# A change to a kernel

A Trainium2 kernel in raw Bass. Each change is traced through the code before it is run; then its result is given, and at the end why.

## The inputs

The reference program's inputs, by name, type and shape:

~~~text
x: float32 [4, 1024, 256]
ctx_768: float32 [4, 77, 192]
mask_BxS2_bk0: bool [4, 77]
L0_xattn_ln_x_g: float32 [192]
L0_xattn_ln_x_b: float32 [192]
L0_xattn_ln_l_g: float32 [256]
L0_xattn_ln_l_b: float32 [256]
L0_xattn_qn_g: float32 [64]
L0_xattn_kn_g: float32 [64]
L0_xattn_Wq: float32 [256, 256]
L0_xattn_Wkv: float32 [512, 192]
L0_xattn_Wlkv: float32 [512, 256]
L0_xattn_Wo: float32 [256, 256]
L0_xattn_bo: float32 [256]
L0_ffn_gate_w: float32 [64, 256]
L0_ffn_gate_bias: float32 [64]
L0_ffn_w_gate: float32 [64, 256, 128]
L0_ffn_w_up: float32 [64, 256, 128]
L0_ffn_w_down: float32 [64, 128, 256]
~~~

## The kernel

This version passes the check below. Parts that the changes do not touch are left out, as marked.

~~~python
from contextlib import ExitStack
import numpy as np
import concourse.bass as bass
from concourse import mybir
F32 = mybir.dt.float32
F32R = mybir.dt.float32r
BF16 = mybir.dt.bfloat16
U32 = mybir.dt.uint32
I32 = mybir.dt.int32
U8 = mybir.dt.uint8
ALU = mybir.AluOpType
ACT = mybir.ActivationFunctionType
AX = mybir.AxisListType
P = 128
B, S, D = 4, 1024, 256
NCTX, DCTX = 77, 192
H, DH = 4, 64
PR = H // 2
TPB = S // P
QT = 4
QW = QT * P
NKT = TPB + 1
# ... lines 23 to 29 stand in the diff
I = 128
ROUTE_SCALE = 2.5
# ... lines 32 to 38 left out
SIDE = 3
RING = 8
PLANES = 3
# ... lines 42 to 48 stand in the diff
BY_QUERIES = ((B - 1, 1),)
def key_order(b):
    return (0, 1, 2, 3, 4, 5, 6, 7, TPB) if b == 0 else (4, 5, 6, 7, 0, 1, 2, 3, TPB)
COST = {"z": {"act": 0.6}, "ln_turn": {"pe": 0.25, "act": 0.95}, "qk": {"pe": 1.3, "act": 1.2}, "split": {"pool": 1.3},
# ... lines 53 to 56 left out
        "qb": {"pe": 0.9, "act": 1.2}, "residual": {"pool": 3.2}, "proj": {"pe": 0.9, "dve": 1.1}, "store": {},
        "hn_scale": {"dve": 0.7}, "hn": {"act": 0.6}, "hn_turn": {"pe": 0.25, "act": 0.4},
        "logits": {"pe": 0.45, "act": 0.25}, "gates": {"dve": 0.9}, "group_sums": {"dve": 2.2}, "groups": {"dve": 0.9},
# ... lines 60 to 67 stand in the diff
          "count", "pos", "slots", "slot_ids", "weights", "scale_weights")
CHOICE_TIME = {"gates": 0.9, "group_sums": 2.2, "groups": 0.85, "mask_groups": 1.4, "bar_groups": 0.45,
               "best": 0.75, "replace": 1.2, "chosen": 0.45, "count": 0.9, "pos": 0.9, "slots": 1.4, "slot_ids": 0.4,
               "weights": 1.2, "scale_weights": 0.65}
# ... lines 72 to 78 stand in the diff
PHASE = 2 * NKT * PR
KEY_PACE = 4
# ... lines 81 to 85 left out
class Plan:
    def __init__(self):
        self.tasks, self.steps, self.blocks = [], [], []
        self.slots, self.load, self.at, self.newest, self.last_scatter = {}, {}, {}, {}, 0
        order = [(b, x, pr) for b in range(B) for x in range(2) for pr in range(PR)]
# ... lines 91 to 97 left out
        for n, blk in enumerate(order[1:]):
# ... lines 99 to 112 left out
        for x, q, at in LAST_ROUTES:
            rows_made = self.row_tasks(B - 1, x, q, q + 2)
            if q:
                last = rows_made.index(("hn", B - 1, x, QT - 1)) + 1
# ... lines 117 to 123 left out
        for g in range(n_slots):
            n, kt = g // 2, g // 2 % NKT
# ... lines 126 to 131 left out
            if g % 2 and kt == NKT - 1:
                self.add("o_copy", *order[n // NKT])
        for g in sorted(self.slots):
# ... lines 135 to 141 stand in the diff
                    B - 1, 1, q, q + 1):
                self.add(*t)
        self.schedule()
    def fill(self, g, cost):
        for e, c in cost.items():
            at = g
            while c > 0:
                have = self.load.get((e, at), 0.0)
                part = min(c, max(SLOT - have, 0.0))
# ... lines 151 to 153 left out
    def put(self, t, first, after=(), room=ROOM):
        first = max([first, self.newest.get(t[0], first)] + [self.at[k] + hop for k, hop in after])
# ... lines 156 to 164 left out
    def chain(self, tasks, first, after=(), pace=0):
        for n, t in enumerate(tasks):
            self.put(t, first + int(pace * n), after)
# ... lines 168 to 174 stand in the diff
    def keys(self, b, first, free, pace):
        begin = max(first, self.at[("stats", b, STATS_PIECES - 1)] + 1 if b else first)
# ... lines 177 to 201 left out
    def maxima(self, blk, first, due):
        b, x, pr = blk
        halves = (0, 1) if b == 0 else (1, 0)
        tasks = [("max", b, x, pr, t, half) for half in halves for t in range(QT)]
# ... lines 206 to 208 left out
        pace = max(due - 3 - first, 0) / len(tasks)
        after = [(("neg", *self.last_blk), 1)] if first > 0 else []
        for n, t in enumerate(tasks):
            made = [(("k_turn", b, QT * t[5] + QT - 1) if t[0] == "max" else ("mask_ctx", b), 1),
                    (("q_turn", b, QT * x + QT - 1), 1)]
            self.put(t, first + int(pace * n), after + made, 1)
        self.put(("neg", *blk), first, [(tasks[-1], 1), (tasks[-2], 1)], 0)
        self.put(("qb", *blk), first, [(("neg", *blk), 1), (("ql", b, KEY_PAIRS - 2), 1)], 0)
        self.last_blk = blk
    def route(self, half, first):
# ... lines 219 to 225 stand in the diff
                self.slots.setdefault(first + n // 4, []).append(t)
            first += len(tasks) // 4
        first = max(first, self.last_scatter)
        pace = 1.0 if half < (B - 2, 1) and x else 0.5
# ... lines 230 to 252 left out
    def route_tasks(self, b, x):
        out = [t for tiles in NORMED.get((b, x), ((0, QT),)) for t in self.row_tasks(b, x, *tiles)]
        last = out.index(("hn", b, x, QT - 1))
        out[last + 1:last + 1] = [("store", b, x), ("residual", b, 1) if x == 0 else ("residual", b + 1, 0)]
        for part in CHOSEN.get((b, x), ((0, QT),)):
# ... lines 258 to 261 left out
    def needs(self, t):
        kind = t[0]
# ... lines 264 to 267 left out
        if kind in ("z", "ln_turn", "split", "qk", "v", "q_turn", "k_turn"):
# ... lines 269 to 345 left out
        elif kind in ("max", "max_ctx"):
# ... lines 347 to 365 left out
            yield "sp", 0.2, [("store", c, y, "sp", 4.0)] + [("hn", c, y, q, "act") for q in range(QT)] if b + x else []
            yield "pool", 3.1, [(*t, "sp", 4.2 if b + x else 40.0)]
# ... lines 368 to 375 stand in the diff
            yield "sp", 0.2, [("proj", *t[1:], q, "dve") for q in range(QT)]
        elif kind == "hn_scale":
            b, x, piece, q0, q1 = t[1:]
            c, y = (b, 0) if x else (b - 1, 1)
            yield "dve", 0.65, [("proj", b, x, q, "dve") for q in range(q0, q1)] + (
# ... lines 381 to 395 left out
        elif kind in CHOICE:
# ... lines 397 to 399 left out
            done = [(CHOICE[n - 1], *t[1:], "dve")] if n else [("logits", b, x, q, "act") for q in range(q0, q1)]
# ... lines 401 to 404 left out
            if kind == "pos":
                yield "pe", 0.15 * (q1 - q0), done
                done = done + [(*t, "pe")]
# ... lines 408 to 416 left out
        elif kind == "scores":
            n = self.step_no[t[1:]]
            b, x, pr, kt = t[1:]
            done = []
# ... lines 421 to 424 left out
            if kt == 0:
                done.append(("qb", b, x, pr, "act"))
                if x == 0:
                    done.append(("kv_done", b, "sp", 4.5) if pr == 0 or not b else ("o_copy", b - 1, 1, 1, "sp", 4.5))
            yield "pe", 0.93, done
            done = [(*t, "pe", -0.46)]
            if n >= NPR:
                done.append(("values", *self.steps[n - NPR], "pe"))
# ... lines 433 to 455 stand in the diff
        if t == ("stats", 1, 0):
            return [("neg", 0, 0, 0, "dve")]
# ... lines 458 to 468 left out
    def schedule(self):
        tasks = self.tasks
        self.block_no = {k: n for n, k in enumerate(self.blocks)}
# ... lines 472 to 474 left out
        self.logits = [t for t in tasks if t[0] == "logits"]
# ... lines 476 to 479 left out
        for n, t in enumerate(tasks):
            parts = list(self.needs(t))
            for e, time, done in parts:
                done = done + self.behind(t, e)
                if e == "pe" and t[0] in UNITS:
                    done = done + [(*k, -time) for other, _, need in parts if other == UNITS[t[0]][1] for k in need
# ... lines 486 to 491 left out
        self.order = {e: [] for e in ENGINES}
        banks = [None] * SIDE
        filled = 0
        self.units = []
        def ready(e, n, t, time, done):
# ... lines 497 to 504 left out
            if e == "pe" and t[0] in UNITS:
                for i in range(UNITS[t[0]][0]):
                    last = banks[(filled + i) % SIDE]
# ... lines 508 to 537 left out
def build(nc, a, out):
    with ExitStack() as ctx:
        def sem(name):
            return ctx.enter_context(nc.semaphore(name))
# ... lines 542 to 548 stand in the diff
                 "slots_made", "rows_made", "scattered0", "scattered1",
                 *[f"w_early{n}" for n in range(3)], *[f"w_loaded{n}" for n in range(W_BUFS)],
# ... lines 551 to 554 left out
def rsqrt(v, link, x, shifted, y, t, pieces=range(4)):
# ... lines 556 to 563 left out
def layernorm_stats(v, link, s, m, b, piece):
    eps_v, scale, scale2, half, shifted = (m[n] for n in ("st_v", "ln_s", "st_r", "st_t", "st_i"))
    mean, var = m["mv"][:, :, 0], m["mv"][:, :, 1]
    lat = slice(0, TPB)
    if piece < 3:
# ... lines 569 to 571 left out
        for j in range(3 * piece, 3 * piece + 3):
            src = m["xin"][:, j, :] if j < TPB else m["xctx"][:]
            rj = P if j < TPB else NCTX
            i = v.bn_stats(m["bn"][0:rj, j, :], src)
        link(i)
    elif piece == 3:
        for j in range(NKT):
            rj = P if j < TPB else NCTX
# ... lines 580 to 597 left out
def program(nc, a, out, slot_rows, sums, s, ctx):
    def sb(name, shape, dt=F32):
        return ctx.enter_context(nc.sbuf_tensor(name, shape, dt))
    with ExitStack() as first:
        def sb_first(name, shape, dt=F32):
            return first.enter_context(nc.sbuf_tensor(name, shape, dt))
# ... lines 604 to 609 left out
        probs = sb_first("probs", [P, NPR, 2, QW])
        oT = sb_first("oT", [P, PR, QW])
# ... lines 612 to 633 left out
    ones = sb("ones_b", [P, P], BF16)
    slot_base = sb("slot_base", [P, E])
# ... lines 636 to 642 stand in the diff
    xin = pool_mem[:, x_at:raw_at].rearrange("p (t d) -> p t d", t=TPB)
    xctx = sb("xctx", [NCTX, DCTX])
# ... lines 645 to 678 left out
    ps_o = ctx.enter_context(nc.psum_tensor("ps_o", [P, 2, QW], F32))
    ps_u = ctx.enter_context(nc.psum_tensor("ps_u", [P, SIDE, 512], F32))
    m = locals()
    def parts(t, count, size):
        return [t[:, size * n:size * (n + 1)] for n in range(count)]
    w_at = parts(pool_2, 8, 3 * D) + parts(K0_2, 5, 3 * D) + parts(Q1a_2, 2, 3 * D) + parts(QL1a_2, 1, 3 * D)
    w_at += parts(Q0_2, 2, 3 * D) + parts(QL0_2, 1, 3 * D) + parts(sq_2, 1, 3 * D) + parts(st_2, 2, 3 * D)
    w_at += parts(K1_2, 5, 3 * D) + parts(Kb_2, 5, 3 * D) + parts(probs_2, 2, 3 * D) + parts(Q1b_2, 2, 3 * D)
    w_at += parts(qbT1_2, 1, 3 * D) + parts(wqkv_lo_2, 2, 3 * D)
# ... lines 688 to 694 stand in the diff
    sum_at = [parts(K1_2, 2, size) + parts(Q0_2, 1, size) + parts(Q1a_2, 1, size),
              parts(pool_2, 3, size) + parts(Kb_2, 1, size), parts(K0_2, 2, size) + parts(Kb_2, 2, size)[1:]
              + parts(Q1b_2, 1, size)]
# ... lines 698 to 701 left out
    units, steps, blocks = plan.units, plan.steps, plan.blocks
    unit_no = {u: i for i, u in enumerate(units)}
    step_no = {u: i for i, u in enumerate(steps)}
    block_no = {u: i for i, u in enumerate(blocks)}
# ... lines 706 to 720 left out
    def bank(u):
        return ps_u[:, unit_no[u] % SIDE, :]
    def wait_full(eng, u):
        eng.wait_ge(s["unit_full"], unit_no[u] + 1)
    def wait_empty(eng, u):
        eng.wait_ge(s["emptied_" + owner(u)], emptied[unit_no[u]])
    def wait_block(eng, blk):
        eng.wait_ge(s["values_done"], NKT * (block_no[blk] + 1))
    def rows_of(j):
        return P if j < TPB else NCTX
    def queries(b, x):
        return (Q0, QL0) if x == 0 else (Q1[b % 2], QL1[b % 2])
    quarters = st[:].rearrange("p c a (g e) d -> p (c a g) (e d)", e=2).rearrange("p k (f d) -> p k f d", f=4)
    def of_block(b, x, n, k):
        return (k // 2, 2 * n + k % 2) if (b, x) in BY_QUERIES else (n, k)
    def raw_pairs(at):
        return raw[:, at % 2].rearrange("p c a (g e) d -> p (c a g) e d", e=2)
    def made(b, j, each=NKT, of=1):
# ... lines 739 to 755 left out
    with ExitStack() as inner, nc.Block() as block:
        inner.enter_context(nc.allow_non_contiguous_dma(reason="small constants"))
        @block.sync
        def _(sp):
            def fill_slots(half):
                mine = slice(half * E // 2, (half + 1) * E // 2)
                sp.dma_start(slot_rows.rearrange("(e p t) r -> p e (t r)", p=P, t=2)[:, mine, :],
                             empty.rearrange("p t r -> p (t r)").unsqueeze(1).to_broadcast([P, E // 2, 2 * ROW])
                             ).then_inc(s["filled"], 16)
# ... lines 765 to 863 left out
        def _(pool):
            n_pool = 0
            def link(ins):
                nonlocal n_pool
                n_pool += 1
                ins.then_inc(s["pool_step"], 1)
                pool.wait_ge(s["pool_step"], n_pool)
            link(pool.memset(ident[:], 0.0))
            pool.affine_select(out=ident[:], in_=ident[:], compare_op=ALU.not_equal, fill=1.0, base=0,
                               pattern=[[-1, P]], channel_multiplier=1).then_inc(s["const_made"], 1)
            pool.memset(rows[1][:], 0.0)
            link(pool.memset(empty, 0.0))
            pool.iota(empty[:, :, D:D + 1], pattern=[[P, 2], [0, 1]], base=NTOK, channel_multiplier=1,
                      allow_small_or_imprecise_dtypes=True).then_inc(s["empty_made"], 1)
            pool.wait_ge(s["empty_made"], 1)
# ... lines 879 to 886 stand in the diff
            pool.iota(slot_base[:], pattern=[[CAP, E]], base=1, channel_multiplier=0,
                      allow_small_or_imprecise_dtypes=True)
            pool.iota(token_id[:], pattern=[[P, TPB]], base=0, channel_multiplier=1,
                      allow_small_or_imprecise_dtypes=True).then_inc(s["const_made"], 1)
            pool.wait_ge(s["w_split"], 1)
            pool.tensor_tensor(wqkv[1][:], wqkv_raw, wqkv[0][:].bitcast(F32), ALU.subtract).then_inc(s["w_split"], 1)
            def scatter(b, x, q, k):
                n = part_no[(b, x, q)]
                if k == 0:
# ... lines 896 to 898 left out
                    pool.wait_ge(s["filled"], 16 * FILLS)
# ... lines 900 to 905 left out
            for t in plan.order["pool"]:
# ... lines 907 to 920 left out
                elif kind == "split":
# ... lines 922 to 927 left out
                    pool.tensor_tensor(low, whole, high.bitcast(F32), ALU.subtract).then_inc(s["split_made"], 1)
                elif kind == "norm_q":
                    b, pair = t[1:]
# ... lines 931 to 937 stand in the diff
                    b, pair = t[1:]
                    at = KEY_PAIRS * b + pair
                    mine = keys_of(pair)
# ... lines 941 to 944 left out
                elif kind == "ql":
# ... lines 946 to 950 left out
                    if b > x:
                        wait_full(pool, ("qb", b - 1 - x, x, PR - 1, 1))
                    for i in range(2):
                        mine = slice(PR * i, PR * (i + 1))
# ... lines 955 to 979 left out
        def _(pe):
# ... lines 981 to 984 left out
            for t in plan.order["pe"]:
# ... lines 986 to 1039 left out
                elif kind == "max":
                    b, x, n, k, half = t[1:]
# ... lines 1042 to 1045 left out
                    for i in range(2):
                        free_bank((*t, i))
                        pe.matmul(bank((*t, i))[:, :], queries(b, x)[0][:, 2 * pr + i, tile * P:(tile + 1) * P],
                                  K[b % 2][:, 2 * pr + i, half * 512:(half + 1) * 512], start=True, stop=True
                                  ).then_inc(s["unit_full"], 1)
                elif kind == "max_ctx":
# ... lines 1052 to 1056 left out
                    for k in range(QT):
                        pr, tile = of_block(b, x, n, k)
                        for i in range(2):
                            part = slice(DH * i, DH * (i + 1))
                            ins = pe.matmul(bank((*t, i))[:, k * NCP:(k + 1) * NCP],
                                            queries(b, x)[0][part, 2 * pr + i, tile * P:(tile + 1) * P],
                                            K[b % 2][part, 2 * pr + i, S:NK], start=(k == 0), stop=(k == QT - 1),
                                            skip_group_check=True)
                            if k == QT - 1:
                                ins.then_inc(s["unit_full"], 1)
                elif kind == "qb":
                    b, x, pr = t[1:]
                    pe.wait_ge(s["neg_made"], 2 * PR * b + PR * x + pr + 1)
                    pe.wait_ge(s["ql_made"], (KEY_PAIRS - 1) * (b + 1))
                    for hh in range(2):
# ... lines 1072 to 1076 left out
                        i.then_inc(s["unit_full"], 1)
                elif kind == "scores":
                    b, x, pr, kt = t[1:]
                    n = step_no[t[1:]]
                    rk = rows_of(kt)
                    if kt == 0:
                        wait_empty(pe, ("qb", b, x, pr, 1))
# ... lines 1084 to 1090 stand in the diff
                        if u >= NSC:
                            pe.wait_ge(s["probs_made"], u - NSC + 1)
                        if (b, x) in BY_QUERIES:
                            for e in range(2):
                                h, mine = 2 * hh + e, slice(2 * P * e, 2 * P * (e + 1))
# ... lines 1096 to 1098 left out
                                i = pe.matmul(dst[:, mine], Kb[:, h, kt * P:kt * P + rk],
                                              qbT[block_no[(b, x, pr)] % 2][:, hh, mine], start=False, stop=(e == 1),
                                              skip_group_check=True)
# ... lines 1102 to 1107 left out
                elif kind == "values":
                    b, x, pr, kt = t[1:]
                    n = step_no[t[1:]]
# ... lines 1111 to 1138 stand in the diff
                        i = pe.matmul(bank(t)[:, 0:D], oT[:, pr, tile * P:(tile + 1) * P], wo[:, pr, :],
                                      start=(pr == 0), stop=(pr == PR - 1))
                    i.then_inc(s["unit_full"], 1)
                elif kind == "hn_turn":
# ... lines 1143 to 1146 left out
                    i.then_inc(s["unit_full"], 1)
                elif kind == "logits":
# ... lines 1149 to 1153 left out
                    i.then_inc(s["unit_full"], 1)
                elif kind == "pos":
                    n = pos_units.index(t)
                    if n == 0:
                        pe.wait_ge(s["const_made"], 2)
                    pe.wait_ge(s["sel_made"], n + 1)
                    first, end = t[3:]
                    for tile in range(first, end):
                        dst = bank(t)[:, tile * E:(tile + 1) * E]
                        pe.matmul(dst, tri[:], selb[:, tile, :], start=(tile == first), stop=False,
                                  skip_group_check=True)
                        i = pe.matmul(dst, ones[:], carry[:, tile, :], start=False, stop=(tile == end - 1),
                                      skip_group_check=True)
                    i.then_inc(s["unit_full"], 1)
# ... lines 1168 to 1209 left out
        def _(act):
            act.wait_ge(s["wqkv_in"], 16 * 3)
            act.activation(wqkv[0][:], wqkv_raw, ACT.Copy).then_inc(s["w_split"], 1)
            for t in plan.order["act"]:
# ... lines 1214 to 1216 left out
                if kind == "z":
                    b, j = t[1:]
                    at = made(b, j)
                    rj, w = rows_of(j), (D if j < TPB else DCTX)
# ... lines 1221 to 1227 left out
                    act.activation(z[0:rj, at % 2, 0:w], src, ACT.Identity, scale=ln_s[0:rj, j:j + 1],
                                   bias=ln_nb[0:rj, j:j + 1]).then_inc(s["z_made"], 1)
                elif kind == "ln_turn":
                    b, j = t[1:]
                    at = made(b, j)
                    rj = rows_of(j)
# ... lines 1234 to 1238 left out
                    if b and plan.split(*before):
                        act.wait_ge(s["split_made"], split_no(*before) + 1)
# ... lines 1241 to 1244 left out
                    for c in range(2):
                        i = act.activation(ln_slot(at)[0:w, c, 0:rj], bank(t)[0:w, c * P:c * P + rj], ACT.Identity,
                                           scale=g_[:, c:c + 1], bias=b_[:, c:c + 1])
                    i.then_inc(s["emptied_act"], 1)
                elif kind == "qk":
                    b, j = t[1:]
                    rj = rows_of(j)
# ... lines 1252 to 1259 left out
                    act.activation(raw[0:rj, pair % 2, c0:2, key_order(b).index(j) % 2].rearrange("p c h d -> p c (h d)"),
                                   src.rearrange("p (c d) -> p c d", d=D), ACT.Copy)
                    act.activation(sq[0:rj, at % 2, H * c0:2 * H, :], src, ACT.Square).then_inc(s["emptied_act"], 1)
                elif kind == "v":
                    b, j = t[1:]
# ... lines 1265 to 1273 stand in the diff
                    act.wait_ge(s["normed"], at + 1)
                    if at:
# ... lines 1276 to 1281 left out
                    mine = of_tiles(pair)
                    act.activation(quarters[:, mine, 0:4:3, :], raw_pairs(at)[:, mine], ACT.Copy
                                   ).then_inc(s["hi_made"], 1)
                elif kind == "q_turn":
# ... lines 1286 to 1288 left out
                    if b and j == 0:
                        wait_block(act, (b - 1, 0, PR - 1))
                    act.activation(dst[:, :, at * P:(at + 1) * P], bank(t).rearrange("p (h q) -> p h q", h=H), ACT.Copy
                                   ).then_inc(s["emptied_act"], 1)
                elif kind == "k_turn":
                    b, j = t[1:]
                    rj = rows_of(j)
                    act.activation(K[b % 2][:, :, j * P:j * P + rj],
                                   bank(t).rearrange("p (h q) -> p h q", h=H)[:, :, 0:rj], ACT.Copy
                                   ).then_inc(s["emptied_act"], 1)
                elif kind == "qb":
                    b, x, pr = t[1:]
                    n = block_no[(b, x, pr)]
                    if n >= 2:
                        wait_block(act, blocks[n - 2])
                    for hh in range(2):
                        wait_full(act, (*t, hh))
                        act.activation(qbT[n % 2][:, hh, :], bank((*t, hh))[0:VW, :], ACT.Copy
                                       ).then_inc(s["emptied_act"], 1)
                elif kind == "scores":
                    b, x, pr, kt = t[1:]
                    n = step_no[t[1:]]
                    if n >= NPR:
# ... lines 1312 to 1318 stand in the diff
                    for hh in range(2):
                        u = 2 * n + hh
                        act.wait_ge(s["scores_full"], u + 1)
                        if kt < TPB:
                            act.activation(probs[:, n % NPR, hh, :], ps_s[:, u % NSC, :], ACT.Exp
                                           ).then_inc(s["probs_made"], 1)
                        else:
                            act.activation(probs[0:rk, n % NPR, hh, :], ps_s[0:rk, u % NSC, :], ACT.Exp,
                                           bias=mask_bias[:, b:b + 1]).then_inc(s["probs_made"], 1)
                elif kind == "o_copy":
                    b, x, pr = t[1:]
                    n = block_no[t[1:]]
# ... lines 1331 to 1346 stand in the diff
                    if tile == plan.normed_with(b, x, tile)[0]:
                        act.wait_ge(s["hn_scaled"], scaled_no[plan.normed_with(b, x, tile)[0], b, x] + 1)
                    if tile == 0:
                        if b == 0:
                            act.wait_ge(s["filled"], 16 * FILLS)
                        else:
                            act.wait_ge(s[f"scattered{x}"], HALF_SCATTERS * b)
                    act.activation(rows[x][:, tile, 0:D], xres[:, tile, :], ACT.Identity,
                                   scale=c_y[:, tile:tile + 1], bias=c_nb[:, tile:tile + 1]).then_inc(s["hn_made"], 1)
                elif kind == "hn_turn":
# ... lines 1357 to 1361 left out
                    act.activation(hnT[:, n % 2, :, :], bank(t)[:, 0:2 * P].rearrange("p (c q) -> p c q", c=2),
                                   ACT.Copy).then_inc(s["emptied_act"], 1)
                elif kind == "logits":
# ... lines 1365 to 1367 left out
                    act.activation(th[:, tile, :], bank(t)[:, 0:E], ACT.Tanh, scale=0.5
                                   ).then_inc(s["emptied_act"], 1)
            def copy(e):
# ... lines 1371 to 1373 left out
                act.activation(xT[e % 2], ps_x[:, e % 2, :, :], ACT.Copy).then_inc(s["turned_copied"], 1)
# ... lines 1375 to 1387 left out
        def _(v):
            n_vec = 0
            def link(ins):
                nonlocal n_vec
                n_vec += 1
                ins.then_inc(s["vec_step"], 1)
                v.wait_ge(s["vec_step"], n_vec)
            v.memset(carry[:], 0.0)
            v.memset(g4[:], 3e38)
            v.memset(mv[:], 1.0)
            for piece in range(STATS_PIECES):
# ... lines 1399 to 1405 stand in the diff
            v.tensor_scalar(masked[:], kept[:], 0.0, None, ALU.is_equal).then_inc(s["mask_made"], 1)
            n_part = 0
            for t in plan.order["dve"]:
# ... lines 1409 to 1427 left out
                elif kind == "rs":
                    b, pair, piece = t[1:]
                    at = KEY_PAIRS * b + pair
                    r, y, half, shifted = (norms(k, at, pair) for k in (rs_v, rs_y, rs_t, rs_i))
# ... lines 1432 to 1439 left out
                elif kind == "max":
                    b, x, pr, tile, half = t[1:]
                    for i in range(2):
                        wait_full(v, (*t, i))
                        v.tensor_reduce(mp[:, i, tile, half:half + 1], bank((*t, i))[:, :], AX.X, ALU.max
                                        ).then_inc(s["emptied_vec"], 1)
                elif kind == "mask_ctx":
                    b = t[1]
# ... lines 1448 to 1454 stand in the diff
                    link(v.tensor_tensor(ctx_first, first_key.to_broadcast(by_head),
                                         masked[:, b, :].unsqueeze(1).to_broadcast(by_head), ALU.mult))
                    link(v.tensor_tensor(ctx_keys, ctx_keys.bitcast(F32), kept[:, b, :].unsqueeze(1).to_broadcast(by_head),
                                         ALU.mult))
                    v.tensor_tensor(ctx_keys, ctx_keys.bitcast(F32), ctx_first, ALU.add).then_inc(s["ctx_masked"], 1)
                elif kind == "max_ctx":
                    for i in range(2):
                        wait_full(v, (*t, i))
                        v.tensor_reduce(mp[:, i, :, 2:3], bank((*t, i))[:, 0:QT * NCP].rearrange("p (q k) -> p q k", q=QT),
                                        AX.X, ALU.max).then_inc(s["emptied_vec"], 1)
                elif kind == "neg":
# ... lines 1466 to 1469 left out
                    if (b, x) in BY_QUERIES:
                        i = v.tensor_scalar(queries(b, x)[1][:, :, 2 * pr:2 * pr + 2, DH].rearrange(
                            "p (g i) t -> p g i t", i=2), mx[:].rearrange("p i (g t) -> p g i t", g=PR), -1.0, None, ALU.mult)
                    else:
# ... lines 1474 to 1491 stand in the diff
                    v.tensor_tensor(xres[:, tile, :], xres[:, tile, :], bank(t)[:, 0:D], ALU.add
                                    ).then_inc(s["emptied_vec"], 1)
# ... lines 1494 to 1496 left out
                elif kind == "hn_scale":
                    b, x, piece, q0, q1 = t[1:]
                    mine = slice(q0, q1)
# ... lines 1500 to 1507 left out
                elif kind == "gates":
                    n_part += 1
                    wait_empty(v, ("logits", b, x, tiles.stop - 1))
# ... lines 1511 to 1658 left out
~~~

## The check

Each version is built for the chip and then run in the instruction-level simulator with its race detector on. The run must end, and the outputs must be finite and agree with the reference within bounds. A version can fail by a data race, a semaphore race, a deadlock, NaN or inf, wrong values, a read of memory that it has not written, or a refusal by the build. The simulator fills memory that was never written with NaN and refuses most reads of bytes that still belong to an earlier tile.

## Change 1, to the kernel above

~~~diff
--- before.py
+++ after.py
@@ -23,7 +23,9 @@
 NCP = NCTX + 1
 NK = S + NCP
 VW = DH + 1
-VP = 3 * DH
+VP = 2 * DH
+QD = 32
+HQ = QW // 2
 NSC = 3
 E, TOPK, G, TG, CAP = 64, 8, 8, 4, 256
 EG = E // G
@@ -42,7 +44,7 @@
 JOIN_PARTS = 4
 W_FREE = (16, 22, 39)
 W_BUFS = W_FREE[-1]
-NPR = 2
+NPR = 3
 KEY_PAIRS = (NKT + 1) // 2
 NORMED = {(B - 1, 0): ((0, 2), (2, 4)), (B - 1, 1): ((0, 2), (2, 3), (3, 4))}
 CHOSEN = {(B - 1, 0): ((0, 2), (2, 4))}
@@ -60,8 +62,8 @@
         "mask_groups": {"dve": 1.4}, "bar_groups": {"dve": 0.45}, "best": {"dve": 0.9},
         "replace": {"dve": 1.2}, "chosen": {"dve": 0.45}, "count": {"dve": 0.8}, "pos": {"pe": 0.6, "dve": 0.9},
         "slots": {"dve": 1.5}, "slot_ids": {"dve": 0.4}, "weights": {"dve": 1.2}, "scale_weights": {"dve": 0.65},
-        "scat": {"pool": 1.3}, "scale": {"dve": 2.3}, "lag": {}}
-SCORES, VALUES, COPIES = {"pe": 0.95, "act": 1.2}, {"pe": 1.75}, {"act": 2.4}
+        "scat": {"pool": 1.3}, "lag": {}, "recip": {"dve": 1.85}, "spread": {"pe": 0.9, "dve": 1.0}}
+SCORES, VALUES, COPIES = {"pe": 0.95, "act": 1.2}, {"pe": 1.5}, {"act": 1.05}
 SLOT = 2.4
 STATS_PIECES = 9
 CHOICE = ("gates", "group_sums", "groups", "mask_groups", "bar_groups", "best", "replace", "chosen",
@@ -72,7 +74,7 @@
 ENGINES = ("pe", "act", "dve", "pool", "sp")
 UNITS = {"ln_turn": (1, "act"), "qk": (1, "act"), "v": (1, "act"), "q_turn": (1, "act"), "k_turn": (1, "act"),
          "max": (2, "dve"), "max_ctx": (2, "dve"), "qb": (2, "act"), "proj": (1, "dve"), "hn_turn": (1, "act"),
-         "logits": (1, "act"), "pos": (1, "dve")}
+         "logits": (1, "act"), "pos": (1, "dve"), "spread": (1, "dve")}
 PATIENCE = 0.3
 FILLS = 5
 HALF_SCATTERS = 16 * QT * TOPK
@@ -135,7 +137,7 @@
             if g >= n_slots:
                 for t in self.slots[g]:
                     self.add(*t)
-        for t in [("scale", *order[-1], q) for q in range(2)]:
+        for t in (("recip", *order[-1]), ("spread", *order[-1])):
             self.add(*t)
         for q in (2, 3):
             for t in self.row_tasks(B - 1, 1, q, q + 1) + [("store", B - 1, 1)] * (q == 3) + self.choice_tasks(
@@ -168,7 +170,7 @@
             after = [(t, 0 if n + 1 < len(tasks) and set(COST[tasks[n + 1][0]]) == set(COST[t[0]]) else 1)]
         return after
     def scales(self, blk, first):
-        self.chain([("scale", *blk, q) for q in range(2)], first + 1, pace=2)
+        self.chain([("recip", *blk), ("spread", *blk)], first + 1, pace=1)
     def stats(self, b, first):
         self.put(("x_next", b), first, [(("z", b - 1, TPB), 1)])
         self.chain([("stats", b, n) for n in range(STATS_PIECES)], first, [(("x_next", b), 4)])
@@ -219,7 +221,7 @@
         b, x = half
         tasks = self.route_tasks(b, x)
         if half < (B - 2, 1):
-            self.chain(tasks, first, [(("scale", b, x, PR - 1, 1), 1)])
+            self.chain(tasks, first, [(("spread", b, x, PR - 1), 1)])
             first = self.at[tasks[-1]] + 1
         else:
             for n, t in enumerate(tasks):
@@ -368,8 +370,8 @@
         elif kind == "proj":
             b, x, q = t[1:]
             c, y = (b, 0) if x else (b - 1, 1)
-            yield "pe", 0.88, [("scale", b, x, q // 2, q % 2, "dve")] if (b, x) in BY_QUERIES else [
-                ("scale", b, x, pr, q // 2, "dve") for pr in range(PR)]
+            yield "pe", 0.88, [("spread", b, x, q // 2, "dve")] if (b, x) in BY_QUERIES else [
+                ("spread", b, x, pr, "dve") for pr in range(PR)]
             yield "dve", 1.15, [(*t, "pe"), ("residual", b, x, "pool")] + (
                 [("hn_scale", c, y, 3, *self.normed_with(c, y, QT - 1), "dve")] if b + x else [])
         elif kind == "store":
@@ -433,23 +435,26 @@
             yield "act", 1.2, done
         elif kind == "values":
             b, x, pr, kt = t[1:]
-            done = [("scores", *t[1:], "act", -0.6)]
+            done = [("scores", *t[1:], "act")]
             n = self.block_no[t[1:4]]
             if kt == 0 and n:
                 done.append(("o_copy", *self.blocks[n - 1], "act"))
-            yield "pe", 1.75, done
+            yield "pe", 1.5, done
         elif kind == "o_copy":
             n = self.block_no[t[1:]]
             done = [("values", *t[1:], NKT - 1, "pe")]
             if n:
-                done += [("scale", *self.blocks[n - 1], q, "dve") for q in range(2)]
+                done.append(("spread", *self.blocks[n - 1], "pe"))
                 if t[3] == 0:
                     done.append(("proj", *self.blocks[n - 1][:2], QT - 1, "pe"))
-            yield "act", 2.4, done
+            yield "act", 1.05, done
             if t[2:] == (1, 1) or t[1:] == (B - 1, 0, PR - 1):
                 yield "sp", 0.3, [("values", *t[1:], NKT - 1, "pe")]
-        elif kind == "scale":
-            yield "dve", 2.35, [("o_copy", *t[1:4], "act")]
+        elif kind == "recip":
+            yield "dve", 1.85, [("o_copy", *t[1:], "act")]
+        elif kind == "spread":
+            yield "pe", 0.9, [("recip", *t[1:], "dve")]
+            yield "dve", 1.0, [(*t, "pe")]
     def behind(self, t, e):
         if t == ("residual", 0, 0) and e == "pool":
             return [("qb", 0, 0, 0, "act")]
@@ -542,7 +547,7 @@
         slot_rows = nc.dram_tensor("slot_rows", [E * CAP, ROW], F32).ap()
         sums = [nc.dram_tensor(f"sum{n}", [NTOK + DUMP, D], F32).ap() for n in range(1, PLANES)]
         names = ["x_loaded", "ctx_loaded", "wqkv_in", "wkvx_in", "qk_g_in", "misc_in", "mask_loaded", "mask_made", "ctx_masked",
-                 "const_made", "empty_made", "pads_made", "filled", "vec_step", "pool_step", "stats_done", "z_made", "split_made", "w_split", "unit_full",
+                 "const_made", "empty_made", "pads_made", "ones_made", "gam_made", "recip_made", "filled", "vec_step", "pool_step", "stats_done", "z_made", "split_made", "w_split", "unit_full",
                  "emptied_act", "emptied_vec", "squares_summed", "rs_made", "normed", "hi_made", "lo_made", "ql_made",
                  "kb_copied0", "kb_copied1", "neg_made", "scores_full", "probs_made", "values_done",
                  "o_copied", "o_scaled", "xres_loaded", "xres_based", "x2_stored", "hn_scaled", "hn_made", "sel_made",
@@ -636,7 +641,8 @@
     token_id = sb("token_id", [P, TPB])
     x_at, raw_at = PR * NKT * VP, PR * NKT * VP + TPB * D
     V = [pool_mem[:, 0:x_at].rearrange("p (g t d) -> p g t d", g=PR, t=NKT), V1[:]]
-    den = sb("den", [P, QW])
+    rden = sb("rden", [P, HQ])
+    ones_q, spread = sb("ones_q", [P, QD]), sb("spread", [P, 2, P])
     staged = probs[:].rearrange("p n h q -> p (n h q)")
     wqkv_raw = staged[:, 0:2 * 3 * D].rearrange("p (c d) -> p c d", c=2)
     qk_g = staged[:, 2 * 3 * D:2 * 3 * D + 2 * DH]
@@ -688,7 +694,8 @@
     xr = parts(wqkv_2, 2, 2 * ROW) + parts(wkvx_2, 1, 2 * ROW) + parts(rows0_2, 2, 2 * ROW)
     xr += parts(rows1_2, 2, 2 * ROW) + parts(qbT0_2, 1, 2 * ROW)
     xr = [k.rearrange("p (t r) -> p t r", t=2) for k in xr]
-    y_out = [k.rearrange("p (t d) -> p t d", t=2) for k in parts(V1_2, 6, 2 * D) + parts(oT_2, 2, 2 * D)]
+    y_out = [k.rearrange("p (t d) -> p t d", t=2) for k in parts(V1_2, 4, 2 * D) + parts(oT_2, 2, 2 * D) + parts(
+        probs_2[:, 2 * 3 * D:], 2, 2 * D)]
     xT = [k.rearrange("p (c q) -> p c q", c=2) for k in parts(QL1b_2, 2, 2 * CAP)]
     silu, hid = parts(xres_2, 4, CAP)[0:2], parts(xres_2, 4, CAP)[2:4]
     size = NTOK // P // JOIN_PARTS * D
@@ -879,8 +886,16 @@
             link(pool.memset(Kb[DH:VW, :, :].bitcast(F32), 1.0))
             link(pool.memset(K[1][:, :, NK - 1:NK].bitcast(F32), 0.0))
             pool.memset(K[0][:, :, NK - 1:NK].bitcast(F32), 0.0).then_inc(s["pads_made"], 1)
-            for v_ in V:
-                pool.memset(v_[:, :, :, DH:2 * DH], 1.0).then_inc(s["pads_made"], 1)
+            pool.memset(ones_q[:], 1.0)
+            link(pool.memset(spread[:], 0.0))
+            for h in range(2):
+                for c in range(2):
+                    k = DH * h + QD * c
+                    i = pool.memset(spread[k:k + 1, c, DH * h:DH * (h + 1)], 1.0)
+                    if (h, c) != (1, 1):
+                        link(i)
+            i.then_inc(s["ones_made"], 1)
+            pool.wait_ge(s["ones_made"], 1)
             link(pool.memset(ones[:], 1.0))
             pool.affine_select(out=tri[:], in_=ones[:], compare_op=ALU.is_gt, fill=0.0, base=0, pattern=[[1, P]],
                                channel_multiplier=-1)
@@ -931,7 +946,7 @@
                     at = KEY_PAIRS * b + pair
                     mine = raw[:, at % 2, 0].rearrange("p a h d -> p (a h) d")
                     if at == 0:
-                        pool.wait_ge(s["pads_made"], 2)
+                        pool.wait_ge(s["gam_made"], 1)
                     pool.tensor_tensor(mine, mine, gam[:].unsqueeze(1).to_broadcast(
                         [P, 2 * H, DH]), ALU.mult).then_inc(s["normed"], 1)
                 elif kind == "lo":
@@ -1084,7 +1099,7 @@
                         if x == 0:
                             pe.wait_ge(s[f"kb_copied{pr}"], 32 * (b + 1))
                             if b == 0:
-                                pe.wait_ge(s["pads_made"], 2)
+                                pe.wait_ge(s["pads_made"], 1)
                     for hh in range(2):
                         h, u = 2 * pr + hh, 2 * n + hh
                         dst = ps_s[0:rk, u % NSC, :]
@@ -1111,28 +1126,41 @@
                     rk = rows_of(kt)
                     if kt == 0:
                         if n == 0:
-                            pe.wait_ge(s["pads_made"], 4)
+                            pe.wait_ge(s["ones_made"], 1)
                         else:
                             pe.wait_ge(s["o_copied"], block_no[(b, x, pr)])
-                    for hh in range(2):
-                        pe.wait_ge(s["probs_made"], 2 * n + hh + 1)
-                        if (b, x) in BY_QUERIES:
-                            for e in range(2):
-                                mine = slice(2 * P * e, 2 * P * (e + 1))
-                                i = pe.matmul(ps_o[:, e, 2 * P * hh:2 * P * (hh + 1)],
-                                              V[b % 2][0:rk, hh, kt, DH * e:DH * e + P], probs[0:rk, n % NPR, hh, mine],
-                                              start=(kt == 0 and hh == 0), stop=(kt == NKT - 1 and hh == 1),
-                                              skip_group_check=True)
-                            continue
-                        i = pe.matmul(ps_o[:, hh, :], V[b % 2][0:rk, pr, kt, DH * hh:DH * hh + P],
-                                      probs[0:rk, n % NPR, hh, :], start=(kt == 0), stop=(kt == NKT - 1))
+                    pe.wait_ge(s["probs_made"], 2 * n + 2)
+                    first, last = kt == 0, kt == NKT - 1
+                    p_ = probs[0:rk, n % NPR]
+                    if (b, x) in BY_QUERIES:
+                        for hh in range(2):
+                            for g in range(4):
+                                pe.matmul(ps_o[QD * g:QD * (g + 1), 0, HQ * hh:HQ * (hh + 1)],
+                                          V[b % 2][0:rk, hh, kt, QD * g:QD * (g + 1)],
+                                          p_[:, hh, HQ * (g // 2):HQ * (g // 2 + 1)], start=(first and hh == 0),
+                                          stop=(last and hh == 1), skip_group_check=True)
+                    else:
+                        for g in range(4):
+                            pe.matmul(ps_o[QD * g:QD * (g + 1), 0, :], V[b % 2][0:rk, pr, kt, QD * g:QD * (g + 1)],
+                                      p_[:, g // 2, :], start=first, stop=last, skip_group_check=True)
+                    for g in range(4):
+                        hh, part = (g % 2, g // 2) if (b, x) in BY_QUERIES else (g // 2, g % 2)
+                        i = pe.matmul(ps_o[QD * g:QD * (g + 1), 1, 0:HQ], ones_q[0:rk, :],
+                                      p_[:, hh, HQ * part:HQ * (part + 1)], start=first, stop=last, skip_group_check=True)
                     i.then_inc(s["values_done"], 1)
+                elif kind == "spread":
+                    pe.wait_ge(s["recip_made"], block_no[t[1:]] + 1)
+                    for c in range(2):
+                        i = pe.matmul(bank(t)[:, HQ * c:HQ * (c + 1)], spread[:, c, :], rden[:], start=(c == 0),
+                                      stop=(c == 1), skip_group_check=True)
+                    i.then_inc(s["unit_full"], 1)
                 elif kind == "proj":
                     b, x, tile = t[1:]
-                    if (b, x) in BY_QUERIES:
-                        pe.wait_ge(s["o_scaled"], 2 * block_no[(b, x, tile // 2)] + tile % 2 + 1)
+                    pr, part = (tile // 2, tile % 2) if (b, x) in BY_QUERIES else (PR - 1, tile // 2)
+                    if part == 0:
+                        pe.wait_ge(s["o_scaled"], block_no[(b, x, pr)] + 1)
                     else:
-                        pe.wait_ge(s["o_scaled"], 2 * block_no[(b, x, PR - 1)] + tile // 2 + 1)
+                        wait_empty(pe, ("spread", b, x, pr))
                     if (b, x, tile) == (0, 0, 0):
                         pe.wait_ge(s["misc_in"], 16 * 4)
                     for pr in range(PR):
@@ -1265,9 +1293,7 @@
                     rj = rows_of(j)
                     if j == key_order(b)[0] and b >= 2:
                         wait_block(act, (b - 2, 1, PR - 1))
-                    v_pairs = V[b % 2].rearrange("p g t (k d) -> p g t k d", d=DH)
-                    act.activation(v_pairs[0:rj, :, j, 0:3:2, :], bank(t)[0:rj, 0:D].rearrange(
-                        "p (g k d) -> p g k d", g=PR, k=2), ACT.Copy).then_inc(s["emptied_act"], 1)
+                    act.activation(V[b % 2][0:rj, :, j, :], bank(t)[0:rj, 0:D].rearrange("p (g d) -> p g d", g=PR), ACT.Copy).then_inc(s["emptied_act"], 1)
                 elif kind == "hi":
                     b, pair = t[1:]
                     at = KEY_PAIRS * b + pair
@@ -1312,7 +1338,7 @@
                         act.wait_ge(s["values_done"], n - NPR + 1)
                     if n == 0:
                         act.wait_ge(s["w_split"], 2)
-                        act.wait_ge(s["pads_made"], 4)
+                        act.wait_ge(s["gam_made"], 1)
                     if b == 0 and kt == TPB:
                         act.wait_ge(s["mask_made"], 1)
                     rk = rows_of(kt)
@@ -1331,17 +1357,14 @@
                     wait_block(act, t[1:])
                     if pr == 0 and n:
                         wait_full(act, ("proj", *blocks[n - 1][:2], QT - 1))
+                    if (b, x) in BY_QUERIES:
+                        act.activation(oT[:, :, HQ * pr:HQ * (pr + 1)],
+                                           ps_o[:, 0, :].rearrange("p (g q) -> p g q", g=PR), ACT.Copy)
+                    else:
+                        act.activation(oT[:, pr, :], ps_o[:, 0, :], ACT.Copy)
                     if n:
-                        act.wait_ge(s["o_scaled"], 2 * n)
-                    for hh in range(2):
-                        mine, other = slice(DH * hh, DH * (hh + 1)), slice(DH * (1 - hh), DH * (2 - hh))
-                        if (b, x) in BY_QUERIES:
-                            act.activation(oT[mine, :, 2 * P * pr:2 * P * (pr + 1)],
-                                           ps_o[mine, hh, :].rearrange("p (g q) -> p g q", g=PR), ACT.Copy)
-                        else:
-                            act.activation(oT[mine, pr, :], ps_o[mine, hh, :], ACT.Copy)
-                        i = act.activation(den[mine, :], ps_o[other, hh, :], ACT.Copy)
-                    i.then_inc(s["o_copied"], 1)
+                        wait_full(act, ("spread", *blocks[n - 1]))
+                    act.activation(rden[:], ps_o[:, 1, 0:HQ], ACT.Copy).then_inc(s["o_copied"], 1)
                 elif kind == "hn":
                     b, x, tile = t[1:]
                     if tile == plan.normed_with(b, x, tile)[0]:
@@ -1399,7 +1422,7 @@
                 layernorm_stats(v, link, s, m, 0, piece)
             v.wait_ge(s["qk_g_in"], 16)
             v.scalar_tensor_tensor(gam[:], qk_g[:, 0:DH], DH ** -0.5, qk_g[:, DH:2 * DH], ALU.mult, ALU.mult
-                                   ).then_inc(s["pads_made"], 1)
+                                   ).then_inc(s["gam_made"], 1)
             v.wait_ge(s["mask_loaded"], 32)
             v.tensor_scalar(mask_bias[:], mask_u8[:], BIG, -BIG, ALU.mult, ALU.add)
             link(v.memset(kept[:, :, NCTX:NCP], 0))
@@ -1448,7 +1471,7 @@
                     wait_empty(v, ("k_turn", b, TPB))
                     wait_empty(v, ("k_turn", b, 0))
                     if b == 0:
-                        v.wait_ge(s["pads_made"], 2)
+                        v.wait_ge(s["pads_made"], 1)
                         v.wait_ge(s["mask_made"], 1)
                     ctx_keys, first_key = K[b % 2][:, :, S:NK], K[b % 2][:, :, 0:1].bitcast(F32)
                     by_head = (P, H, NCP)
@@ -1474,18 +1497,20 @@
                         i = v.tensor_scalar(queries(b, x)[1][:, 2 * pr:2 * pr + 2, :, DH:VW], mx[:].unsqueeze(3), -1.0,
                                             None, ALU.mult)
                     i.then_inc(s["neg_made"], 1)
-                elif kind == "scale":
-                    b, x, pr, half = t[1:]
-                    mine = slice(2 * P * half, 2 * P * (half + 1))
-                    v.wait_ge(s["o_copied"], block_no[t[1:4]] + 1)
-                    if (b, x) in BY_QUERIES:
-                        tile = 2 * pr + half
-                        sums_ = den[:].rearrange("p (g q) -> p g q", g=PR)[:, :, half * P:(half + 1) * P]
-                        out_ = oT[:, :, tile * P:(tile + 1) * P]
-                    else:
-                        sums_, out_ = den[:, mine], oT[:, pr, mine]
-                    link(v.reciprocal(sums_, sums_))
-                    v.tensor_tensor(out_, out_, sums_, ALU.mult).then_inc(s["o_scaled"], 1)
+                elif kind == "recip":
+                    v.wait_ge(s["o_copied"], block_no[t[1:]] + 1)
+                    v.reciprocal(rden[:], rden[:]).then_inc(s["recip_made"], 1)
+                elif kind == "spread":
+                    b, x, pr = t[1:]
+                    wait_full(v, t)
+                    for half in range(2):
+                        if (b, x) in BY_QUERIES:
+                            tile = 2 * pr + half
+                            by_ = bank(t).rearrange("p (g q) -> p g q", g=PR)[:, :, half * P:(half + 1) * P]
+                            out_ = oT[:, :, tile * P:(tile + 1) * P]
+                        else:
+                            by_, out_ = bank(t)[:, HQ * half:HQ * (half + 1)], oT[:, pr, HQ * half:HQ * (half + 1)]
+                        v.tensor_tensor(out_, out_, by_, ALU.mult).then_inc(s["emptied_vec" if half else "o_scaled"], 1)
                 elif kind == "proj":
                     b, x, tile = t[1:]
                     v.wait_ge(s["xres_based"], QT * (2 * b + x) + tile + 1)
~~~

### Trace

1. Hunks in order.
- `VP` 192 to 128; new `QD` 32, `HQ` 256; `NPR` 2 to 3 (`probs` grows).
- Plan: `scale` replaced by `recip` and `spread`; `spread` becomes a `ps_u` unit owned by dve; costs and `needs` follow.
- New semaphores `ones_made`, `gam_made`, `recip_made`.
- `den` replaced by `rden` [128,256]; new `ones_q` [128,32], `spread` [128,2,128]; `y_out` takes 4 parts of `V1_2` and 2 of `probs_2[:, 1536:]`.
- Pool: ones columns of V dropped; `ones_q` and `spread` filled; the `pads_made` wait of `norm_q` becomes `gam_made`; the `pads_made` waits on PE and DVE recounted.
- PE `values`: column tiles of 32 into `ps_o` bank 0, sums into bank 1; new `spread` matmuls; new `proj` waits.
- ACT: dense V copy; `o_copy` rewritten, the wait on `o_scaled` removed.
- DVE: `recip`, `spread`.

2. Start partitions of the new memsets. `k = DH * h + QD * c` gives 0, 32, 64, 96, each the start of a 32-partition quadrant, one partition wide, SBUF, on Pool. The zero memset of `spread` is linked before the first, and each is linked except the last, which is followed by `pool.wait_ge(s["ones_made"], 1)`. `ones_q` has no increment of its own; it is the instruction before `link(pool.memset(spread[:], 0.0))`, covers the same 128 partitions, and the GPSIMD queue is FIFO per core, so `ones_made` stands after it.

3. `pads_made` counts. Before: K[0] pad 1, two V memsets, gam 1, total 4. After: only the K[0] memset, total 1, and all remaining printed waits ask for 1. `gam_made` has one increment, waited at 1 by pool `norm_q` and by ACT at n == 0, which protects `qk_g` inside `probs` from the Exp writes. Each wait has one possible source.

4. Accumulation in `values`. Group g writes partitions 32g to 32g+31, start 0/32/64/96, legal column tiles. The Trainium skill (PSUM — Partial Sum Buffer) states that a first matmul clears bits over the bank only in the quadrants it writes, so the four groups are independent. In the `BY_QUERIES` branch hh = 0 starts at kt = 0 per quadrant, hh = 1 writes columns 256:512 with clear bits and overwrites. Bank 1 has `start=first` per quadrant. V columns 32g:32g+32 belong to head g // 2 of the pair, matched with `p_[:, g // 2, :]`.

5. Denominators. Normal block: quadrant g = 2hh + part holds head hh, queries 256·part onward. `spread[k, c, 64h:64h+64] = 1` picks row 64h + 32c, quadrant 2h + c, into output partitions of head h, columns 256c onward: equal to the `oT[:, pr, :]` layout. `BY_QUERIES`: hh = g % 2, part = g // 2, so quadrant g holds pair g % 2, head-in-pair g // 2; row 64h + 32c gives pair c, head h, which is the `(g q)` view used by `by_`. All 128 partitions of `rden` are written and hold positive sums, so the zero rows of `spread` multiply finite values.

6. `rden` ordering. ACT writes it after `wait_full(act, ("spread", *blocks[n - 1]))`, the completion of PE's read, which came after `recip_made` n. DVE waits `o_copied` n+1, PE waits `recip_made` n+1. For n = 0, 7, 15 the targets are 1, 8, 16 on both. The first PE `spread` read of `spread` follows the `ones_made` wait at `values` n = 0 in the PE stream.

7. `ps_o` reuse. `o_copied` rides on the second ACT copy, after the bank 0 copy on the in-order ScalarE queue; PE waits `o_copied >= block_no` at kt = 0. `probs_made >= 2n+2` covers both heads; `n % 3` slots are freed by `values_done >= n - NPR + 1`.

8. Removed wait `act.wait_ge(s["o_scaled"], 2 * n)`: can ACT's `oT` write meet DVE's scaling of the earlier block?
- pr = 0, n = 2: ACT waits for PE `proj` tile 3 of half (0,0), which did `wait_empty(pe, ("spread", 0, 0, 1))`; `emptied_vec` is on the last multiply. Ordered.
- pr = 1, n = 1: ACT writes `oT[:, 1, :]`, DVE for block 0 touches `oT[:, 0, :]`; disjoint bytes. For later pr = 1 blocks outside `BY_QUERIES`, the last users of `oT[:, 1, :]` were the previous half's `proj`, waited at n−1 by ACT.
- `BY_QUERIES`, n = 15: ACT writes columns 256:512, DVE and `proj` tiles 0, 1 use 0:256. Disjoint.
DVE's read of `oT` follows `wait_full(v, t)`, chained through `recip_made` and `o_copied` to the ACT copy.

9. `proj` waits. `o_scaled` now rises once per block, on half 0. Tiles 0, 1 of half (0,0): `o_scaled >= 2`, the half 0 multiply of block 1; block 0's multiplies stand earlier on the in-order DVE queue. Tiles 2, 3 wait for the emptied unit. `BY_QUERIES` tile 0: pr 0, part 0, target 15; tile 1: emptied; tile 2: 16. The bank is released only by the half 1 multiply, after both reads.

10. Does PE `spread` wait for its `ps_u` bank to be empty? The printed `max` branch calls `free_bank` itself for its two-unit tasks, and `spread` has no such call. The printed `pos` and `proj` branches, single units, have none either: `pos` is printed whole, from `n = pos_units.index(t)` to the increment, and `proj` is whole in the diff. Their bank release must therefore come from the loop head keyed on `UNITS`, lines 986 onward, which are left out; `"spread": (1, "dve")` gives it the same entry form as `pos`. `owner` and `emptied` are left out as well. The DVE side adds exactly one `emptied_vec` per unit and PE one `unit_full`.

11. Cycle check. ACT `o_copy` n waits on PE `spread` n−1, which needs `recip` n−1 and a free bank; `needs` lists `("spread", *self.blocks[n - 1], "pe")`, so the plan orders it. The `values` need on `scores` act now matches the wait for both heads. PE `spread` bank owners earlier in unit order are placed by `ready`. No printed cycle forms.

12. Operands and space. fp32 moving and stationary as before; DVE multiply has one PSUM input, all starting at partition 0. SBUF per partition: `probs` +4096 B; two V −4608 B; `rden` −1024 B; `ones_q` +128, `spread` +1024: net −384 B. `V1_2` holds 2·9·128 = 2304 floats, 4 parts of 512 fit. `probs_2` holds 3072: `w_at` uses 0:1536, `y_out` 1536:2560, no overlap. `pool_mem` sizing is left out; if it follows `VP` it shrinks 1152 floats, and `parts(pool_2, 8, 768)` needs 6144 against 2304 + 2048 + raw (2·2·2·4·64 = 2048) = 6400, which fits. `sum_at` sizes cannot be formed without `NTOK`; 3·1024·2 = 6144 would also fit at `size` 2048. The guard on first `y_out` writes into `probs` is left out; `V1` and `probs` are last read by the same `values` step, and six plus two parts keeps the count at 8.

13. Weighing. No printed line gives a certain fault. Possible ones, in order: the `spread` bank write if the unseen loop head does not cover it, then late-phase aliasing of `y_out`, then a build refusal of the column tile at 96. The riskiest new access is ACT's `oT` write without `o_scaled`, closed by `wait_full(act, ("proj", *blocks[n - 1][:2], QT - 1))` and disjoint slices. The forecast is a pass.

Verdict before the run: it passes the check (chance of passing: 66 in 100).

### Result

The version passed the check.

## Why change 1 passed

A near version failed with a data race:

~~~text
PsumBankConflict: PSUM bank conflict (core 0): PE WRITE(ps_o) and the earlier DVE READ(ps_o) both use PSUM bank 4, partitions 0-31, and nothing orders them: the earlier instruction is DVE instruction #213 and engine PE is only synchronized with DVE instructions through #211.
Prior Instruction I-10817 : DVE Reciprocal wait:S[values_done]>=9 out=[dt.float32@rden_set:[[256, 128], [1, 256]]] in=[dt.float32@ps_o_set+512:[[1024, 128], [1, 256]]]  update:S[recip_made]++1
[cut]
~~~

From that version to this one (the hunks that bear on the fault; 2 others are left out):

~~~diff
--- before.py
+++ after.py
@@ -741,6 +739,4 @@
         return (Q0, QL0) if x == 0 else (Q1[b % 2], QL1[b % 2])
     quarters = st[:].rearrange("p c a (g e) d -> p (c a g) (e d)", e=2).rearrange("p k (f d) -> p k f d", f=4)
-    def dens(b, x, pr):
-        return ps_o[:, 1, HQ * (block_no[(b, x, pr)] % 2):HQ * (block_no[(b, x, pr)] % 2 + 1)]
     def of_block(b, x, n, k):
         return (k // 2, 2 * n + k % 2) if (b, x) in BY_QUERIES else (n, k)
@@ -1134,6 +1130,4 @@
                         else:
                             pe.wait_ge(s["o_copied"], block_no[(b, x, pr)])
-                            if block_no[(b, x, pr)] >= 2:
-                                pe.wait_ge(s["recip_made"], block_no[(b, x, pr)] - 1)
                     pe.wait_ge(s["probs_made"], 2 * n + 2)
                     first, last = kt == 0, kt == NKT - 1
@@ -1152,5 +1146,5 @@
                     for g in range(4):
                         hh, part = (g % 2, g // 2) if (b, x) in BY_QUERIES else (g // 2, g % 2)
-                        i = pe.matmul(dens(b, x, pr)[QD * g:QD * (g + 1), :], ones_q[0:rk, :],
+                        i = pe.matmul(ps_o[QD * g:QD * (g + 1), 1, 0:HQ], ones_q[0:rk, :],
                                       p_[:, hh, HQ * part:HQ * (part + 1)], start=first, stop=last, skip_group_check=True)
                     i.then_inc(s["values_done"], 1)
@@ -1365,9 +1359,11 @@
                         wait_full(act, ("proj", *blocks[n - 1][:2], QT - 1))
                     if (b, x) in BY_QUERIES:
-                        i = act.activation(oT[:, :, HQ * pr:HQ * (pr + 1)],
+                        act.activation(oT[:, :, HQ * pr:HQ * (pr + 1)],
                                            ps_o[:, 0, :].rearrange("p (g q) -> p g q", g=PR), ACT.Copy)
                     else:
-                        i = act.activation(oT[:, pr, :], ps_o[:, 0, :], ACT.Copy)
-                    i.then_inc(s["o_copied"], 1)
+                        act.activation(oT[:, pr, :], ps_o[:, 0, :], ACT.Copy)
+                    if n:
+                        wait_full(act, ("spread", *blocks[n - 1]))
+                    act.activation(rden[:], ps_o[:, 1, 0:HQ], ACT.Copy).then_inc(s["o_copied"], 1)
                 elif kind == "hn":
                     b, x, tile = t[1:]
@@ -1503,12 +1499,8 @@
                     i.then_inc(s["neg_made"], 1)
                 elif kind == "recip":
-                    n = block_no[t[1:]]
-                    wait_block(v, t[1:])
-                    if n:
-                        wait_full(v, ("spread", *blocks[n - 1]))
-                    v.reciprocal(rden[:], dens(*t[1:])).then_inc(s["recip_made"], 1)
+                    v.wait_ge(s["o_copied"], block_no[t[1:]] + 1)
+                    v.reciprocal(rden[:], rden[:]).then_inc(s["recip_made"], 1)
                 elif kind == "spread":
                     b, x, pr = t[1:]
-                    v.wait_ge(s["o_copied"], block_no[t[1:]] + 1)
                     wait_full(v, t)
                     for half in range(2):
~~~

The weakest place is bank 1 of `ps_o`, where TensorE accumulates the softmax sums. The next block's `values` writes it again at kt = 0. Two lines keep it right: `act.activation(rden[:], ps_o[:, 1, 0:HQ], ACT.Copy).then_inc(s["o_copied"], 1)` makes ScalarE the only printed reader and carries the increment, and `pe.wait_ge(s["o_copied"], block_no[(b, x, pr)])` holds TensorE until that read is complete. VectorE then runs `v.reciprocal(rden[:], rden[:])` in SBUF.

The near version let VectorE read PSUM directly, `v.reciprocal(rden[:], dens(*t[1:]))`, with `dens` alternating between the two 256-column halves of the same bank. In `values`, TensorE waited on `recip_made` only from block 2, and only for the block two back. The message names the read: DVE Reciprocal I-10817, `values_done>=9` (block 0), `ps_o_set+512` (bank 1). The writer is cut off; it is likely block 1's `ones_q` matmul into partitions 0-31, columns 256:512, which waited for the `oT` copy and for `probs_made`, not for `recip_made`.

The deciding rule comes from the Trainium skill (PSUM — Partial Sum Buffer) and agrees with the message: two engines must be ordered per bank and quadrant, not per address; disjoint columns still collide, raising an error and corrupting reads. Neither version was run on a chip, and the simulator pass settles nothing there.

The trace in hindsight. Step 7 decided it: `o_copied` rides on the bank 1 copy and TensorE waits for it at kt = 0. The trace never stated the bank-and-quadrant rule for that read, though its ordering argument covers it. Step 12 has a false figure: 4608 B is the saving of one V (2·9·64·4), so two V save 9216 B and the net is −4992 B if `pool_mem` follows `VP`; −384 B counts one V alone, and the total shrinks either way. Step 10 is wrong that `proj` is whole in the diff: its matmul and its increment stand in the kernel listing, and they hold no `free_bank` call either. Step 10 rested on the left-out loop head for `free_bank`, and on other left-out lines for `owner` and `emptied`. Step 12 guessed the `pool_mem` size, the raw size 2048, `size` 2048 and the guard on `y_out` in `probs`. Step 11 leaned on the partly printed `ready`. The result settles, for the build and simulator only, the three doubts of step 13: the `spread` bank release, the `y_out` aliasing, and the column tile at partition 96.

To carry over. When a change double-buffers a matmul output in two column halves of one PSUM bank, or gives a PSUM bank a new reader, check that TensorE's next write to that bank and quadrant waits on the completion of the last read by every other engine, whichever columns it touched.
